# A change to a kernel

A Trainium2 kernel in Tile for eight cores. Each change is traced through the code before it is run; then its result is given, and at the end why.

## The inputs

From the reference program:

~~~python
kernel_name = 'mk_sandwich_d1_jaxref_r4_e4b3e1'
~~~

The reference program's inputs, by name, type and shape, before any split over the cores:

~~~text
L0_attn_x: bfloat16 [8, 512, 256]
L0_attn_W_qkv: bfloat16 [768, 256]
L0_attn_W_o: bfloat16 [256, 256]
L0_attn_W_LTM: bfloat16 [16, 16, 16]
L0_attn_V_gs: bfloat16 [16]
L0_attn_V_T0: bfloat16 [16]
L0_attn_beta_tau: bfloat16 [16]
L0_attn_beta_gm: bfloat16 [16]
L0_attn_C_ch: bfloat16 [16]
L0_attn_gamma: bfloat16 [16]
L0_attn_alpha_ppd: bfloat16 [1]
L0_attn_IC_threshold: bfloat16 [1]
L0_ffn_W_fc: bfloat16 [1024, 256]
L0_ffn_W_proj: bfloat16 [256, 1024]
~~~

## The kernel

This version passes the check below.

~~~python
import ml_dtypes
import numpy as np
from concourse import mybir
F32, F16, BF16 = mybir.dt.float32, mybir.dt.float16, mybir.dt.bfloat16
ALU = mybir.AluOpType
ACT = mybir.ActivationFunctionType
EPS = 1e-5
SCALE = 256.0
def input_shard_spec():
    eight = ("core_a", "core_b", "hbm")
    return {"L0_attn_x": (eight, None, None), "L0_ffn_W_fc": (eight, None), "L0_ffn_W_proj": (None, eight)}
def _spike_thresholds(beta=0.9, threshold=1.0, steps=5):
    f = np.float32
    def count(y):
        mem, n = f(0), 0
        for _ in range(steps):
            reset = f(1.0) if mem - f(threshold) > 0 else f(0.0)
            mem = f(f(f(beta) * mem) + y) - f(reset * f(threshold))
            n += int(mem - f(threshold) > 0)
        return n
    res = []
    for k in range(1, steps + 1):
        lo, hi = f(0), f(4)
        while True:
            mid = f((np.float64(lo) + np.float64(hi)) / 2)
            if mid <= lo or mid >= hi:
                break
            if count(mid) >= k:
                hi = mid
            else:
                lo = mid
        res.append(float(lo))
    return res
def _constants():
    p = np.arange(128)
    eye = np.eye(128)
    blk = (p[:, None] // 16 == p[None, :] // 16).astype(np.float64)
    perm = np.zeros((128, 128))
    perm[p, (p % 16) * 8 + p // 16] = 1
    ind = (p[:, None] % 16 == np.arange(16)[None, :]).astype(np.float64)
    mh = (p[:, None] // 16 == np.arange(8)[None, :]).astype(np.float64)
    sel = np.zeros((128, 4, 128))
    for g in range(2):
        sel[g * 8 + p % 8, g, p] = 1
        sel[g * 8 + p // 16, 2 + g, p] = 1
    cb = np.concatenate([eye, eye - blk / 16, blk / 16, perm, ind, mh], 1)
    dl, h = np.meshgrid(np.arange(4), np.arange(8), indexing="ij")
    me = ((p[:, None, None] // 8 % 4 == dl) & (p[:, None, None] % 8 == h)).reshape(128, 32)
    ch = np.concatenate([eye, np.repeat(me, 16, axis=1), mh], 1)
    cen = (np.eye(256) - 1 / 256).reshape(2, 128, 256).transpose(1, 0, 2).reshape(128, 512)
    return (cb.astype(ml_dtypes.bfloat16), sel[:16].reshape(16, 512).astype(ml_dtypes.bfloat16),
            ch.astype(np.float16), cen.astype(np.float16))
def kernel(tc, ins, outs):
    nc = tc.nc
    x_in, out = ins["L0_attn_x"], outs[0]
    theta = _spike_thresholds()
    cb_np, sel_np, ch_np, cen_np = _constants()
    cb_d = nc.inline_tensor(cb_np, name="const_bf")
    sel_d = nc.inline_tensor(sel_np, name="const_sel")
    ch_d = nc.inline_tensor(ch_np, name="const_fp")
    cen_d = nc.inline_tensor(cen_np, name="const_cen")
    v, s, pe, gp = nc.vector, nc.scalar, nc.tensor, nc.gpsimd
    E = mybir.EngineType
    with (
        tc.sbuf_pool(name="res", bufs=1) as res,
        tc.sbuf_pool(name="wk", bufs=3) as wk,
        tc.sbuf_pool(name="w2", bufs=2) as w2,
        tc.sbuf_pool(name="w4", bufs=4) as w4,
    ):
      with (
        tc.psum_pool(name="pev", bufs=2) as pev,
        tc.psum_pool(name="ps", bufs=2) as ps,
        tc.psum_pool(name="py", bufs=1) as py,
      ):
        s.preload_act_table_set("natural_log_exp_and_others")
        def T(shape, dt, name):
            return res.tile(shape, dt, name=name)
        def bank(name="sm", dt=F32, shape=None):
            return (py if name[0] == "y" else ps).tile([128] + list(shape or [512]), dt, name=name)
        def ev():
            return pev.tile([128, 2, 512], F32, name="ev")
        zz = T([128, 512], BF16, "zz")
        v.memset(zz[:], 0.0)
        xb = T([128, 4, 256], BF16, "xb")
        xv = x_in[:, :, :].rearrange("o (c j) d -> c (o j) d", j=4)
        wqkv = T([128, 6, 256], BF16, "wqkv")
        wqv = ins["L0_attn_W_qkv"][:, :].rearrange("(b p) d -> p b d", p=128)
        cb = T([128, cb_np.shape[1]], BF16, "cb")
        selt = T([16, 512], BF16, "selt")
        ch = T([128, ch_np.shape[1]], F16, "ch")
        cen = T([128, 2, 256], F16, "cen")
        wn = T([128, 2, 16], BF16, "wn")
        pr = [T([16, 4], BF16, f"pr{i}") for i in range(2)]
        wo = T([128, 2, 256], BF16, "wo")
        wfl = T([128, 4, 128], BF16, "wfl")
        def param(eng, i):
            n = ["V_gs", "V_T0", "beta_tau", "C_ch", "beta_gm", "gamma", "alpha_ppd", "IC_threshold"][i]
            src = ins["L0_attn_" + n][:].rearrange("(h o) -> h o", o=1)
            eng.dma_start(out=pr[i // 4][:, i % 4 : i % 4 + 1], in_=src if i < 6 else src.broadcast_to([16, 1]))
        nc.sync.dma_start(out=xb[:, 0:2], in_=xv[:, 0:2])
        s.dma_start(out=xb[:, 2:4], in_=xv[:, 2:4])
        gp.dma_start(out=wn[:], in_=ins["L0_attn_W_LTM"][:, :, :].rearrange("(g h) d e -> (h d) g e", g=2))
        nc.sync.dma_start(out=wqkv[:, 2:6], in_=wqv[:, 2:6])
        param(gp, 2)
        param(s, 0)
        nc.sync.dma_start(out=cb[:], in_=cb_d[:, :])
        param(gp, 3)
        param(s, 1)
        nc.sync.dma_start(out=selt[:], in_=sel_d[:, :])
        nc.sync.dma_start(out=ch[:], in_=ch_d[:, :])
        param(gp, 4)
        param(gp, 5)
        nc.sync.dma_start(out=wqkv[:, 0:2], in_=wqv[:, 0:2])
        param(nc.sync, 6)
        param(nc.sync, 7)
        nc.sync.dma_start(out=wfl[:, 0:2], in_=ins["L0_ffn_W_fc"][:, :].rearrange("p (b d) -> p b d", b=2))
        nc.sync.dma_start(out=wfl[:, 2:4], in_=ins["L0_ffn_W_proj"][:, :].rearrange("(b p) d -> p b d", p=128))
        nc.sync.dma_start(out=wo[:], in_=ins["L0_attn_W_o"][:, :].rearrange("(b p) d -> p b d", p=128))
        nc.sync.dma_start(out=cen[:], in_=cen_d[:, :].rearrange("p (k d) -> p k d", k=2))
        identb, mcen, j16, permc, ind, mhb = (
            cb[:, 0:128], cb[:, 128:256], cb[:, 256:384], cb[:, 384:512], cb[:, 512:528], cb[:, 528:536])
        sel = selt[:].rearrange("p (q m) -> p q m", q=4)
        identh, mexp, mhh = ch[:, 0:128], ch[:, 128:640], ch[:, 640:648]
        XR = T([128, 4, 2, 4, 4, 4, 8], F16, "XR")
        S = T([128, 8, 514], F16, "S")
        rd = T([128, 4, 2, 16], F16, "rd")
        rp = T([128, 5, 2, 16], F32, "rp")
        rc4 = T([128, 2, 4, 4, 128], F32, "rc4")
        every = [T([128, 8, 256], BF16, f"every{j}") for j in range(4)]
        mine = [T([128, 256], BF16, f"mine{j}") for j in range(4)]
        wfp = T([128, 4, 128], F16, "wfp")
        wfT8 = T([128, 8, 512], F16, "wfT8")
        cc_ctx = tc.collective(replica_groups=[list(range(8))], shared_outs=[e[:] for e in every] + [wfT8[:]], sems=5)
        cc = cc_ctx.__enter__()
        order = tc.manual_schedule(engines={E.PE, E.DVE, E.Activation, E.Pool})
        order.__enter__()
        gp.memset(S[:, :, 0:1], 0.0)
        gp.memset(rd[:, 3], 1.0)
        gp.memset(rp[:, 0], 1.0)
        def rstd_of(var, name, n, eps=EPS, scale=1.0):
            t = w2.tile([128, n], F32, name="ln_" + name)
            s.activation(t[:], var, ACT.Ln, bias=eps, scale=scale)
            r = w2.tile([128, n], F32, name="rs_" + name)
            s.activation(r[:], t[:], ACT.Exp, scale=-0.5)
            return r
        def warm(n):
            w = bank("y1")
            for _ in range(n):
                pe.matmul(w[:], zz[:, 0:128], zz[:], start=True, stop=True)
        warm(9)
        st1 = T([128, 4, 6], F32, "st1")
        mv1 = T([128, 4, 2], F32, "mv1")
        rs1 = [None, None]
        for h in range(2):
            for j in (2 * h, 2 * h + 1):
                v.bn_stats(st1[:, j, :], xb[:, j, :])
            for j in (2 * h, 2 * h + 1):
                v.bn_aggr(mv1[:, j, :], st1[:, j, :])
            rs1[h] = rstd_of(mv1[:, 2 * h : 2 * h + 2, 1], "l1", 2)
        wqT = T([128, 2, 256], F16, "wqT")
        wkT = T([128, 2, 256], F16, "wkT")
        wvT = T([128, 2, 2, 16, 8], F16, "wvT")
        tk = bank(shape=[2, 256])
        for kt in range(2):
            for g in range(2):
                pe.matmul(tk[:, kt, g * 128 : (g + 1) * 128], wqkv[:, 2 + g, kt * 128 : (kt + 1) * 128], mcen, start=True, stop=True)
        s.copy(wkT[:], tk[:])
        bd = T([128, 2, 8, 16], BF16, "bd")
        for g in range(2):
            gp.tensor_tensor(
                bd[:, g], mhb.unsqueeze(2).broadcast_to([128, 8, 16]), wn[:, g].unsqueeze(1).broadcast_to([128, 8, 16]), op=ALU.mult)
        gp.memset(XR[:].rearrange("p j g q l m h -> p (j g q l m h)").bitcast(mybir.dt.uint32), 0)
        xn = T([128, 4, 256], F16, "xn")
        xnT = T([128, 2, 4, 128], F16, "xnT")
        tps = []
        for h in range(2):
            tps.append(py.tile([128, 2, 2, 128], F16, name=f"y{h}"))
            for j in (2 * h, 2 * h + 1):
                v.tensor_scalar(xn[:, j, :], xb[:, j, :], mv1[:, j, 0:1], rs1[h][:, j % 2 : j % 2 + 1], op0=ALU.subtract, op1=ALU.mult)
                for kt in range(2):
                    pe.transpose(tps[h][:, kt, j % 2, :], xn[:, j, kt * 128 : (kt + 1) * 128], identh)
            s.copy(xnT[:, :, 2 * h : 2 * h + 2, :], tps[h][:])
            if h == 0:
                tv = bank(dt=BF16, shape=[4, 128])
                for kt in range(2):
                    for g in range(2):
                        pe.transpose(tv[:, kt * 2 + g, :], wqkv[:, 4 + g, kt * 128 : (kt + 1) * 128], identb)
        s.copy(wvT[:].rearrange("p k g d h -> p (k g) d h"), tv[:].rearrange("p k (h d) -> p k d h", h=8))
        nm1 = T([128, 4], F32, "nm1")
        mh32 = T([128, 8], F32, "mh32")
        gp.tensor_copy(mh32[:], mhb)
        def per_head(dst, t):
            for i in range(4):
                pe.matmul(dst[:, i // 2, (i % 2) * 8 : (i % 2) * 8 + 4], sel[:, i, :], t[:], start=True, stop=True)
        pv_ps = bank(shape=[6, 16])
        pe.matmul(pv_ps[:, 0:2, :], permc, wn[:], start=True, stop=True)
        for g in range(2):
            pe.matmul(pv_ps[:, 2 + g, :], bd[:, g].rearrange("p h e -> p (h e)"), ind, start=True, stop=True)
        per_head(pv_ps[:, 4:6, :], pr[0])
        pvs = T([128, 6, 16], F32, "pvs")
        v.tensor_copy(pvs[:, 0:4], pv_ps[:, 0:4])
        v.tensor_copy(pvs[:, 4:6].rearrange("p a (b i) -> p a b i", i=8)[:, :, :, 0:4], pv_ps[:, 4:6].rearrange("p a (b i) -> p a b i", i=8)[:, :, :, 0:4])
        pv = pvs[:, 0:4, :]
        prm = pvs[:, 4:6, :].rearrange("p a (b i) -> p (a b) i", i=8)
        def project(lhs, t):
            for kt in range(2):
                pe.matmul(t, lhs(kt), xnT[:, kt].rearrange("p j c -> p (j c)"), start=kt == 0, stop=kt == 1)
        q16 = [T([128, 512], F16, f"q16_{g}") for g in range(2)]
        k16 = [T([128, 512], F16, f"k16_{g}") for g in range(2)]
        v16 = [T([128, 512], F16, f"v16_{g}") for g in range(2)]
        qz = [T([128, 4, 128], F16, f"qz_{g}") for g in range(2)]
        ksq = [T([128, 512], BF16, f"ksq_{g}") for g in range(2)]
        kps = [None, None]
        def k_proj(g):
            kps[g] = bank(f"y{g}")
            project(lambda kt: wkT[:, kt, g * 128 : (g + 1) * 128], kps[g][:])
            s.activation(ksq[g][:], kps[g][:], ACT.Square)
        def v_proj(g):
            vp = bank()
            project(lambda kt: wvT[:, kt, g].rearrange("p d h -> p (d h)"), vp[:])
            return vp
        def q_proj(g):
            qp = bank()
            project(lambda kt: wqT[:, kt, g * 128 : (g + 1) * 128], qp[:])
            s.copy(q16[g][:], qp[:])
        def q_zero(g):
            gp.tensor_copy(qz[g][:].rearrange("p j c -> p (j c)"), q16[g][:])
            gp.memset(qz[g][:, :, 0:1], 0.0)
        def k_rstd(g):
            kv = bank()
            pe.matmul(kv[:], j16, ksq[g][:], start=True, stop=True)
            kl = w2.tile([128, 512], F32, name="kl")
            s.activation(kl[:], kv[:], ACT.Ln, bias=EPS)
            s.activation(kl[:], kl[:], ACT.Exp, scale=-0.5)
            return kl
        def k_norm(g, kl):
            v.tensor_tensor(k16[g][:], kps[g][:], kl[:], op=ALU.mult)
        def b16(ap):
            return ap.broadcast_to([128, 4, 16])
        def b2(i):
            return prm[:, 2:4, i : i + 1].broadcast_to([128, 2, 16])
        def bb(i):
            return prb[:, :, i : i + 1].broadcast_to([128, 2, 16])
        k_proj(0)
        dv = T([128, 4, 1], F32, "dv")
        v.tensor_tensor(dv[:], prm[:, :, 0:1], prm[:, :, 1:2], op=ALU.subtract)
        V4 = T([128, 4, 16], F32, "V4")
        v.tensor_tensor(V4[:], pv, b16(dv[:]), op=ALU.add)
        ab = T([128, 4, 16], F32, "ab")
        v.scalar_tensor_tensor(ab[:], V4[:], -1.0, V4[:], op0=ALU.mult, op1=ALU.max)
        s.activation(ab[:], ab[:], ACT.Exp, scale=-1.0)
        s.activation(ab[:], ab[:], ACT.Ln, bias=1.0)
        nbt = T([128, 4, 1], F32, "nbt")
        v.reciprocal(nbt[:], prm[:, :, 3:4])
        v.scalar_tensor_tensor(nbt[:], prm[:, :, 2:3], -1.0, nbt[:], op0=ALU.mult, op1=ALU.mult)
        wB = T([128, 2, 16], F16, "wB")
        XW = T([128, 2, 16, 8], F16, "XW")
        gp.tensor_scalar(wB[:], pv[:, 2:4, :], SCALE, None, op0=ALU.mult)
        gp.tensor_tensor(
            XW[:].rearrange("p g d h -> p (g d) h"), wB[:].rearrange("p g d -> p (g d)").unsqueeze(2).broadcast_to([128, 32, 8]),
            mhh.unsqueeze(1).broadcast_to([128, 32, 8]), op=ALU.mult)
        gp.tensor_scalar(nm1[:], mv1[:, :, 0], -1.0, None, op0=ALU.mult)
        vp0 = v_proj(0)
        v.tensor_copy(v16[0][:], vp0[:])
        kl0 = k_rstd(0)
        sp = T([128, 4, 16], F32, "sp")
        v.scalar_tensor_tensor(sp[:], V4[:], 0.0, ab[:], op0=ALU.max, op1=ALU.add)
        lnr = T([128, 4, 16], F32, "lnr")
        v.tensor_tensor(lnr[:], sp[:], b16(nbt[:]), op=ALU.mult)
        for j in range(3):
            s.activation(rd[:, j], lnr[:, 0:2], ACT.Exp, scale=float(3 - j))
        XE = T([128, 2, 4, 32, 16], F16, "XE")
        def build_xe(g, a, b):
            m = slice(a * 8, b * 8)
            n = (b - a) * 8
            v.tensor_tensor(
                XE[:, g, :, m],
                mexp.rearrange("p (m e) -> p m e", e=16)[:, m].unsqueeze(1).broadcast_to([128, 4, n, 16]),
                rd[:, :, g].unsqueeze(2).broadcast_to([128, 4, n, 16]),
                op=ALU.mult,
            )
        pb_ps = bank(shape=[2, 16])
        per_head(pb_ps, pr[1])
        prb = T([128, 2, 4], F32, "prb")
        v.tensor_copy(prb[:], pb_ps[:, 1].rearrange("p (b i) -> p b i", i=8)[:, :, 0:4])
        warm(6)
        sg = T([128, 2, 16], F32, "sg")
        v.tensor_tensor(sg[:], V4[:, 2:4], sp[:, 2:4], op=ALU.subtract)
        th = T([128, 2, 16], F32, "th")
        v.tensor_tensor(th[:], sp[:, 2:4], b2(2), op=ALU.mult)
        v.tensor_tensor(th[:], th[:], bb(3), op=ALU.subtract)
        v.tensor_tensor(th[:], th[:], bb(2), op=ALU.mult)
        v.tensor_single_scalar(th[:], th[:], 30.0, op=ALU.min)
        build_xe(0, 0, 1)
        s.activation(rp[:, 4], lnr[:, 2:4], ACT.Exp, scale=4.0)
        s.activation(sg[:], sg[:], ACT.Exp)
        s.activation(th[:], th[:], ACT.Exp, scale=2.0)
        for w in (1, 2, 3):
            s.activation(rp[:, w], lnr[:, 2:4], ACT.Exp, scale=float(w))
        def build_rc4(g, dl):
            src = rp[:, 4, g].rearrange("p (q l) -> p q l", l=4)[:, :, dl : dl + 1].broadcast_to([128, 4, 128])
            if g == 0:
                gp.tensor_copy(rc4[:, g, dl], src)
            else:
                s.copy(rc4[:, g, dl], src)
            gp.memset(rc4[:, g, dl, :, 0:1], 0.0)
        for dl in range(3):
            build_rc4(0, dl)
        tq = bank(dt=BF16, shape=[2, 256])
        for kt in range(2):
            for g in range(2):
                pe.transpose(tq[:, kt, g * 128 : (g + 1) * 128], wqkv[:, g, kt * 128 : (kt + 1) * 128], identb)
        k_norm(0, kl0)
        build_xe(0, 1, 4)
        y16 = [T([128, 512], F16, f"y16_{g}") for g in range(2)]
        ys, ves, Us, Gs, rs_, qks = [None] * 2, {}, {}, {}, {}, {}
        def expand(u):
            g, dl = divmod(u, 4)
            ves[u] = wk.tile([128, 4, 512], F16, name="ve")
            Us[u] = wk.tile([128, 4, 512], F16, name="U")
            for i in range(2):
                e = ev()
                for j in range(4):
                    for q in (2 * i, 2 * i + 1):
                        pe.matmul(
                            e[:, q % 2, j * 128 : (j + 1) * 128],
                            XE[q * 32 : (q + 1) * 32, g, j, dl * 8 : (dl + 1) * 8].rearrange("p h e -> p (h e)"),
                            v16[g][q * 32 : (q + 1) * 32, j * 128 : (j + 1) * 128],
                            start=True, stop=True)
                s.copy(ves[u][:, 2 * i : 2 * i + 2, :], e[:])
        def outer(u, i, eng):
            pair = slice(2 * i, 2 * i + 2)
            eng.tensor_tensor(
                Us[u][:, pair, :], ves[u][:, pair, :], k16[u // 4][:].unsqueeze(1).broadcast_to([128, 2, 512]), op=ALU.mult)
        def state_mm(u):
            P = bank()
            for j in range(4):
                pe.matmul(P[:].rearrange("p (q c) -> p q c", q=4), identh, Us[u][:, :, j * 128 : (j + 1) * 128], start=j == 0, stop=j == 3)
            return P
        def scan(u, P):
            g, dl = divmod(u, 4)
            v.tensor_tensor_scan(S[:, u, 1:513], rc4[:, g, dl].rearrange("p q c -> p (q c)"), P[:], 0.0, op0=ALU.mult, op1=ALU.add)
        def query(u):
            g = u // 4
            G = Gs[u] = wk.tile([128, 4, 4, 128], F16, name="G")
            v.tensor_tensor(
                G[:], S[:, u, 0:512].rearrange("p (q c) -> p q c", q=4).unsqueeze(2).broadcast_to([128, 4, 4, 128]),
                qz[g][:].unsqueeze(1).broadcast_to([128, 4, 4, 128]), op=ALU.mult)
        def lag_qk(g, l, eng):
            n = (4 - l) * 128
            qk = qks[g, l] = wk.tile([128, 512], F16, name="qk")
            eng.tensor_tensor(qk[:, 0:n], q16[g][:, l * 128 : 512], k16[g][:, 0:n], op=ALU.mult)
        def lag_z(g, l):
            n = (4 - l) * 128
            z = bank()
            pe.matmul(z[:, 0:n], XB[:, l, g].rearrange("p d h -> p (d h)"), qks[g, l][:, 0:n], start=True, stop=True)
            z16 = wk.tile([128, 512], F16, name="z16")
            s.copy(z16[:, 0:n], z[:, 0:n])
            rs_[g, l] = z16
        def lag_r(g, l):
            n = (4 - l) * 128
            r16 = wk.tile([128, 512], F16, name="r16")
            v.tensor_tensor(r16[:, 0:n], rs_[g, l][:, 0:n], v16[g][:, 0:n], op=ALU.mult)
            rs_[g, l] = r16
        def lag_acc(g, l):
            pe.matmul(ys[g][:, l * 128 : 512], identh, rs_[g, l][:, 0 : 512 - l * 128], start=False, stop=False, skip_group_check=True)
        def open_y(g):
            ys[g] = bank(f"y{g}")
            pe.matmul(ys[g][:], XW[:, g].rearrange("p d h -> p (d h)"), q16[g][:], start=True, stop=False, skip_group_check=True)
        def readout(u):
            g, dl = divmod(u, 4)
            for j in range(4):
                for q in range(4):
                    pe.matmul(
                        ys[g][q * 32 : (q + 1) * 32, j * 128 : (j + 1) * 128],
                        XR[:, j, g, q, dl].rearrange("p m h -> p (m h)"),
                        Gs[u][:, q, j, :], start=False, stop=dl == 3, skip_group_check=True)
        expand(0)
        warm(6)
        s.copy(wqT[:], tq[:])
        q_proj(0)
        q_zero(0)
        outer(0, 0, v)
        gb = T([128, 2, 1], F32, "gb")
        v.scalar_tensor_tensor(gb[:], prb[:, :, 0:1], SCALE, prb[:, :, 1:2], op0=ALU.mult, op1=ALU.mult)
        cf = T([128, 2, 16], F32, "cf")
        v.tensor_tensor(cf[:], sp[:, 2:4], sg[:], op=ALU.mult)
        v.tensor_scalar_add(th[:], th[:], 1.0)
        v.reciprocal(th[:], th[:])
        outer(0, 1, v)
        expand(1)
        v.tensor_scalar(th[:], th[:], -2.0, 1.0, op0=ALU.mult, op1=ALU.add)
        v.tensor_tensor(cf[:], cf[:], gb[:].broadcast_to([128, 2, 16]), op=ALU.mult)
        v.tensor_tensor(cf[:], cf[:], th[:], op=ALU.mult)
        CR = T([128, 5, 2, 16], F32, "CR")
        v.tensor_tensor(CR[:], rp[:], cf[:].unsqueeze(1).broadcast_to([128, 5, 2, 16]), op=ALU.mult)
        XB = T([128, 4, 2, 16, 8], F16, "XB")
        def build_xr():
            v.tensor_tensor(
                XR[:].rearrange("p j g q l m h -> p (j g q) (l m) h")[:, :, 0:16:5, :],
                CR[:, 1:5].rearrange("p w g (q l) -> p (w g q) l", l=4).unsqueeze(3).broadcast_to([128, 32, 4, 8]),
                mhh.unsqueeze(1).unsqueeze(1).broadcast_to([128, 32, 4, 8]), op=ALU.mult)
        def build_xb(hs):
            for h in hs:
                s.activation(
                    XB[:].rearrange("p l g d h -> p (l g d) h")[:, :, h], CR[:, 0:4].rearrange("p l g d -> p (l g d)"),
                    ACT.Copy, scale=mh32[:, h : h + 1])
        woT = T([128, 2, 256], F16, "woT")
        wop = T([128, 4, 16, 8], F16, "wop")
        def wo_t():
            to = bank(shape=[2, 256])
            for g in range(2):
                for b in range(2):
                    pe.matmul(to[:, g, :], wop[:, b * 2 + g].rearrange("p d h -> p (d h)"), cen[:, b, :], start=b == 0, stop=b == 1)
            s.copy(woT[:], to[:])
        def ffn_weights():
            tf = bank(dt=BF16, shape=[4, 128])
            for b in range(4):
                pe.transpose(tf[:, b, :], wfl[:, b, :], identb)
            s.copy(wfp[:], tf[:])
            inc = cc.remote_dma_broadcast_einops(
                wfT8[:], wfp[:].rearrange("p b f -> p (b f)"), remote_sem=cc.sems[4], repeat="R p f -> S p R f")
            cc.wait_inc(cc.sems[4], inc, acquire=[wfT8[:]])
        z_at = {2: [(0, 0)], 3: [(0, 1)], 4: [(0, 2), (0, 3)], 5: [(1, 0)], 6: [(1, 1), (1, 2), (1, 3)]}
        for u in range(8):
            P = state_mm(u)
            if u == 0:
                k_proj(1)
            scan(u, P)
            if u == 0:
                build_xr()
                build_xe(1, 0, 1)
            if u == 1:
                k_norm(1, kl1)
            if u < 7:
                outer(u + 1, 0, gp)
                outer(u + 1, 1, v)
            for gl in z_at.get(u - 1, ()):
                lag_r(*gl)
            query(u)
            if u == 0:
                build_xe(1, 1, 4)
            if u == 0:
                vp1 = v_proj(1)
                s.copy(v16[1][:], vp1[:])
                build_rc4(0, 3)
            for gl in z_at.get(u, ()):
                lag_z(*gl)
            for gl in z_at.get(u + 1, ()):
                lag_qk(*gl, gp)
            if u < 6:
                expand(u + 2)
            if u < 4:
                build_rc4(1, u)
            if u == 0:
                kl1 = k_rstd(1)
            if u == 1:
                q_proj(1)
                build_xb(range(8))
                open_y(0)
            if u == 2:
                q_zero(1)
                ffn_weights()
            if u == 4:
                gp.tensor_copy(wop[:], wo[:].rearrange("p b (g h d) -> p (b g) d h", g=2, h=8))
            if u == 5:
                open_y(1)
            if u == 6:
                wo_t()
            for gl in z_at.get(u - 1, ()):
                lag_acc(*gl)
            if u > 0:
                readout(u - 1)
            if u == 5:
                s.activation(y16[0][:], ys[0][:], ACT.Copy, scale=1.0 / SCALE)
        readout(7)
        for h in range(2):
            s.activation(y16[1][:, h * 256 : (h + 1) * 256], ys[1][:, h * 256 : (h + 1) * 256], ACT.Copy, scale=1.0 / SCALE)
        order.__exit__(None, None, None)
      with (
        tc.psum_pool(name="pa", bufs=4) as pa,
        tc.psum_pool(name="ph", bufs=2) as ph,
        tc.psum_pool(name="pb", bufs=2) as pb,
      ):
        order = tc.manual_schedule(engines={E.PE})
        order.__enter__()
        w8 = wfT8[:].rearrange("p r (b f) -> p r b f", b=4)
        st = [{} for _ in range(4)]
        def sumsq(src, name, bias=None):
            a = w4.tile([128, 1], F32, name="ss" + name)
            junk = w4.tile([128, 256], F16, name="junk")
            s.activation(junk[:], src, ACT.Square, bias=0.0 if bias is None else bias, accum_out=a[:])
            return a
        def t0(j):
            op = st[j]["op"] = pa.tile([128, 256], F32, name="pa")[:]
            for g in range(2):
                pe.matmul(op, y16[g][:, j * 128 : (j + 1) * 128], woT[:, g, :], start=g == 0, stop=g == 1)
            st[j]["rs"] = rstd_of(sumsq(op, "a")[:], f"a{j}", 1, scale=1 / 256)
        def t1(j):
            x2 = st[j]["x2"] = w4.tile([128, 256], F32, name="x2")
            v.scalar_tensor_tensor(x2[:], st[j]["op"], st[j]["rs"][:], xb[:, j, :], op0=ALU.mult, op1=ALU.add)
            st[j]["rsb"] = rstd_of(sumsq(x2[:], "b", nm1[:, j : j + 1])[:], f"b{j}", 1, scale=1 / 256)
        def t2(j):
            xf = w4.tile([128, 256], F16, name="xf")
            tp = pb.tile([128, 2, 256], F16, name="pb")[:, :, 0:128]
            v.tensor_scalar(xf[:], st[j]["x2"][:], mv1[:, j, 0:1], st[j]["rsb"][:], op0=ALU.subtract, op1=ALU.mult)
            for kt in range(2):
                pe.transpose(tp[:, kt, :], xf[:, kt * 128 : (kt + 1) * 128], identh)
            xfT = st[j]["xfT"] = w4.tile([128, 2, 128], F16, name="xfT")
            s.copy(xfT[:], tp)
        def t3(j):
            h16 = st[j]["h16"] = w4.tile([128, 8, 128], F16, name="h16")
            hr = w4.tile([128, 8, 128], F16, name="hr")
            for half in range(2):
                hp = ph.tile([128, 4, 128], F32, name="ph")
                sl = slice(4 * half, 4 * half + 4)
                for f in range(4):
                    for kt in range(2):
                        pe.matmul(hp[:, f, :], w8[:, 4 * half + f, kt, :], st[j]["xfT"][:, kt, :], start=kt == 0, stop=kt == 1)
                s.activation(hr[:, sl], hp[:], ACT.Relu)
                v.tensor_tensor(h16[:, sl], hr[:, sl], hr[:, sl], op=ALU.mult)
        def t4(j):
            yp = pb.tile([128, 2, 128], F32, name="pb")
            for dk in range(2):
                for f in range(8):
                    pe.matmul(yp[:, dk, :], w8[:, f, 2 + dk, :], st[j]["h16"][:, f, :], start=f == 0, stop=f == 7)
            yf = st[j]["yf"] = w4.tile([128, 256], F16, name="yf")
            s.copy(yf[:], yp[:].rearrange("p k c -> p (k c)"))
        def t5(j):
            cnt = st[j]["cnt"] = pa.tile([128, 256], F32, name="pa")[:]
            cmp = w4.tile([128, 5, 256], F16, name="cmp")
            acc = w4.tile([128, 2, 256], F16, name="acc")
            def spike(k):
                v.tensor_single_scalar(cmp[:, k], st[j]["yf"][:], theta[k], op=ALU.is_gt)
            spike(0)
            spike(1)
            gp.tensor_tensor(acc[:, 0], cmp[:, 0], cmp[:, 1], op=ALU.add)
            spike(2)
            spike(3)
            v.tensor_tensor(acc[:, 1], cmp[:, 2], cmp[:, 3], op=ALU.add)
            spike(4)
            for n, t in enumerate((acc[:, 1], cmp[:, 4], acc[:, 0])):
                for dk in range(2):
                    pe.matmul(cnt, t[:, dk * 128 : (dk + 1) * 128], cen[:, dk, :], start=n + dk == 0, stop=n + dk == 3)
        def t6(j):
            rsc = rstd_of(sumsq(st[j]["cnt"], "c")[:], f"c{j}", 1, eps=25.0 * EPS, scale=1 / 256)
            v.scalar_tensor_tensor(mine[j][:], st[j]["cnt"], rsc[:], st[j]["x2"][:], op0=ALU.mult, op1=ALU.add)
            st[j]["inc"] = cc.remote_dma_broadcast_einops(every[j][:], mine[j][:], remote_sem=cc.sems[j], repeat="R p f -> S p R f")
        for j in range(4):
            t0(j)
        w = ph.tile([128, 512], F32, name="ph")
        for _ in range(10):
            pe.matmul(w[:], zz[:, 0:128], zz[:], start=True, stop=True)
        stages = (t1, t2, t3, t4, t5, t6)
        for step in range(len(stages) + 3):
            for j in range(4):
                if 0 <= step - j < len(stages):
                    stages[step - j](j)
        order.__exit__(None, None, None)
        ov = out[:, :, :].rearrange("r (c j) d -> c j r d", j=4)
        for j in range(4):
            cc.wait_inc(cc.sems[j], st[j]["inc"], acquire=[every[j][:]])
        cc_ctx.__exit__(None, None, None)
        for j in range(4):
            nc.sync.dma_start(out=ov[:, j], in_=every[j][:])
~~~

## The check

Each version is built for the chip and then run in the instruction-level simulator with its race detector on. The run must end, and the outputs must be finite and agree with the reference within bounds. A version can fail by a data race, a semaphore race, a deadlock, NaN or inf, wrong values, a read of memory that it has not written, or a refusal by the build. The simulator fills memory that was never written with NaN and refuses most reads of bytes that still belong to an earlier tile. Tile gives a tile its slot at its first write; tiles of one tag take their slots in the order in which the code first writes them, while other ready work may be reordered; a deadlock over slots is found when the kernel is built. The race detector takes semaphore waits and drains, with what follows from them, as order. Queue order serves between TensorE's matmuls and transposes, except in the row-tile case below; on another engine it does not order a compute instruction's write after an earlier compute instruction's read, whatever the distance. It also counts as data races, when nothing orders them, two engines on one PSUM bank and 32-partition quadrant, reads included; two matmuls from different row tiles of one tiling mode into one bank and quadrant; and two Pool instructions in which different Q7 cores both read or both write the same 16 partitions, the cores being counted from each operand's start partition. A wait on an engine's compute instruction covers its earlier compute instructions. Most reads of SBUF or PSUM bytes last written under another tensor's name are refused, padding included.

## Change 1, to the kernel above

~~~diff
--- before.py
+++ after.py
@@ -69,14 +69,16 @@
     ):
       with (
         tc.psum_pool(name="pev", bufs=2) as pev,
-        tc.psum_pool(name="ps", bufs=2) as ps,
+        tc.psum_pool(name="pp", bufs=2) as pp,
+        tc.psum_pool(name="ps", bufs=1) as ps,
         tc.psum_pool(name="py", bufs=1) as py,
       ):
         s.preload_act_table_set("natural_log_exp_and_others")
         def T(shape, dt, name):
             return res.tile(shape, dt, name=name)
         def bank(name="sm", dt=F32, shape=None):
-            return (py if name[0] == "y" else ps).tile([128] + list(shape or [512]), dt, name=name)
+            pool = {"sm": ps, "P": pp, "y": py, "ev": pev}[name]
+            return pool.tile([128] + list(shape or [512]), dt, name=name)
         def ev():
             return pev.tile([128, 2, 512], F32, name="ev")
         zz = T([128, 512], BF16, "zz")
@@ -144,9 +146,9 @@
             s.activation(r[:], t[:], ACT.Exp, scale=-0.5)
             return r
         def warm(n):
-            w = bank("y1")
+            w = ev()
             for _ in range(n):
-                pe.matmul(w[:], zz[:, 0:128], zz[:], start=True, stop=True)
+                pe.matmul(w[:, 0], zz[:, 0:128], zz[:], start=True, stop=True)
         warm(9)
         st1 = T([128, 4, 6], F32, "st1")
         mv1 = T([128, 4, 2], F32, "mv1")
@@ -174,21 +176,19 @@
         xnT = T([128, 2, 4, 128], F16, "xnT")
         tps = []
         for h in range(2):
-            tps.append(py.tile([128, 2, 2, 128], F16, name=f"y{h}"))
+            tps.append(bank("P", F16, [2, 2, 128]))
             for j in (2 * h, 2 * h + 1):
                 v.tensor_scalar(xn[:, j, :], xb[:, j, :], mv1[:, j, 0:1], rs1[h][:, j % 2 : j % 2 + 1], op0=ALU.subtract, op1=ALU.mult)
                 for kt in range(2):
                     pe.transpose(tps[h][:, kt, j % 2, :], xn[:, j, kt * 128 : (kt + 1) * 128], identh)
             s.copy(xnT[:, :, 2 * h : 2 * h + 2, :], tps[h][:])
             if h == 0:
-                tv = bank(dt=BF16, shape=[4, 128])
+                tv = bank("ev", BF16, [4, 128])
                 for kt in range(2):
                     for g in range(2):
                         pe.transpose(tv[:, kt * 2 + g, :], wqkv[:, 4 + g, kt * 128 : (kt + 1) * 128], identb)
         s.copy(wvT[:].rearrange("p k g d h -> p (k g) d h"), tv[:].rearrange("p k (h d) -> p k d h", h=8))
         nm1 = T([128, 4], F32, "nm1")
-        mh32 = T([128, 8], F32, "mh32")
-        gp.tensor_copy(mh32[:], mhb)
         def per_head(dst, t):
             for i in range(4):
                 pe.matmul(dst[:, i // 2, (i % 2) * 8 : (i % 2) * 8 + 4], sel[:, i, :], t[:], start=True, stop=True)
@@ -212,27 +212,28 @@
         ksq = [T([128, 512], BF16, f"ksq_{g}") for g in range(2)]
         kps = [None, None]
         def k_proj(g):
-            kps[g] = bank(f"y{g}")
+            kps[g] = bank("y")
             project(lambda kt: wkT[:, kt, g * 128 : (g + 1) * 128], kps[g][:])
             s.activation(ksq[g][:], kps[g][:], ACT.Square)
-        def v_proj(g):
-            vp = bank()
+        def v_proj(g, name):
+            vp = bank(name)
             project(lambda kt: wvT[:, kt, g].rearrange("p d h -> p (d h)"), vp[:])
             return vp
-        def q_proj(g):
-            qp = bank()
+        def q_proj(g, name):
+            qp = bank(name)
             project(lambda kt: wqT[:, kt, g * 128 : (g + 1) * 128], qp[:])
             s.copy(q16[g][:], qp[:])
         def q_zero(g):
             gp.tensor_copy(qz[g][:].rearrange("p j c -> p (j c)"), q16[g][:])
             gp.memset(qz[g][:, :, 0:1], 0.0)
-        def k_rstd(g):
-            kv = bank()
+        def k_var(g, name):
+            kv = bank(name)
             pe.matmul(kv[:], j16, ksq[g][:], start=True, stop=True)
             kl = w2.tile([128, 512], F32, name="kl")
             s.activation(kl[:], kv[:], ACT.Ln, bias=EPS)
+            return kl
+        def k_exp(kl):
             s.activation(kl[:], kl[:], ACT.Exp, scale=-0.5)
-            return kl
         def k_norm(g, kl):
             v.tensor_tensor(k16[g][:], kps[g][:], kl[:], op=ALU.mult)
         def b16(ap):
@@ -260,15 +261,21 @@
             XW[:].rearrange("p g d h -> p (g d) h"), wB[:].rearrange("p g d -> p (g d)").unsqueeze(2).broadcast_to([128, 32, 8]),
             mhh.unsqueeze(1).broadcast_to([128, 32, 8]), op=ALU.mult)
         gp.tensor_scalar(nm1[:], mv1[:, :, 0], -1.0, None, op0=ALU.mult)
-        vp0 = v_proj(0)
+        vp0 = v_proj(0, "P")
+        tq = bank(dt=BF16, shape=[2, 256])
+        for kt in range(2):
+            for g in range(2):
+                pe.transpose(tq[:, kt, g * 128 : (g + 1) * 128], wqkv[:, g, kt * 128 : (kt + 1) * 128], identb)
         v.tensor_copy(v16[0][:], vp0[:])
-        kl0 = k_rstd(0)
+        v.tensor_copy(wqT[:], tq[:])
+        kl0 = k_var(0, "P")
         sp = T([128, 4, 16], F32, "sp")
         v.scalar_tensor_tensor(sp[:], V4[:], 0.0, ab[:], op0=ALU.max, op1=ALU.add)
         lnr = T([128, 4, 16], F32, "lnr")
         v.tensor_tensor(lnr[:], sp[:], b16(nbt[:]), op=ALU.mult)
         for j in range(3):
             s.activation(rd[:, j], lnr[:, 0:2], ACT.Exp, scale=float(3 - j))
+        k_exp(kl0)
         XE = T([128, 2, 4, 32, 16], F16, "XE")
         def build_xe(g, a, b):
             m = slice(a * 8, b * 8)
@@ -283,15 +290,15 @@
         per_head(pb_ps, pr[1])
         prb = T([128, 2, 4], F32, "prb")
         v.tensor_copy(prb[:], pb_ps[:, 1].rearrange("p (b i) -> p b i", i=8)[:, :, 0:4])
-        warm(6)
+        warm(3)
         sg = T([128, 2, 16], F32, "sg")
         v.tensor_tensor(sg[:], V4[:, 2:4], sp[:, 2:4], op=ALU.subtract)
         th = T([128, 2, 16], F32, "th")
         v.tensor_tensor(th[:], sp[:, 2:4], b2(2), op=ALU.mult)
         v.tensor_tensor(th[:], th[:], bb(3), op=ALU.subtract)
+        build_xe(0, 0, 1)
         v.tensor_tensor(th[:], th[:], bb(2), op=ALU.mult)
         v.tensor_single_scalar(th[:], th[:], 30.0, op=ALU.min)
-        build_xe(0, 0, 1)
         s.activation(rp[:, 4], lnr[:, 2:4], ACT.Exp, scale=4.0)
         s.activation(sg[:], sg[:], ACT.Exp)
         s.activation(th[:], th[:], ACT.Exp, scale=2.0)
@@ -304,12 +311,8 @@
             else:
                 s.copy(rc4[:, g, dl], src)
             gp.memset(rc4[:, g, dl, :, 0:1], 0.0)
-        for dl in range(3):
+        for dl in range(4):
             build_rc4(0, dl)
-        tq = bank(dt=BF16, shape=[2, 256])
-        for kt in range(2):
-            for g in range(2):
-                pe.transpose(tq[:, kt, g * 128 : (g + 1) * 128], wqkv[:, g, kt * 128 : (kt + 1) * 128], identb)
         k_norm(0, kl0)
         build_xe(0, 1, 4)
         y16 = [T([128, 512], F16, f"y16_{g}") for g in range(2)]
@@ -333,7 +336,7 @@
             eng.tensor_tensor(
                 Us[u][:, pair, :], ves[u][:, pair, :], k16[u // 4][:].unsqueeze(1).broadcast_to([128, 2, 512]), op=ALU.mult)
         def state_mm(u):
-            P = bank()
+            P = bank("P")
             for j in range(4):
                 pe.matmul(P[:].rearrange("p (q c) -> p q c", q=4), identh, Us[u][:, :, j * 128 : (j + 1) * 128], start=j == 0, stop=j == 3)
             return P
@@ -365,7 +368,7 @@
         def lag_acc(g, l):
             pe.matmul(ys[g][:, l * 128 : 512], identh, rs_[g, l][:, 0 : 512 - l * 128], start=False, stop=False, skip_group_check=True)
         def open_y(g):
-            ys[g] = bank(f"y{g}")
+            ys[g] = bank("y")
             pe.matmul(ys[g][:], XW[:, g].rearrange("p d h -> p (d h)"), q16[g][:], start=True, stop=False, skip_group_check=True)
         def readout(u):
             g, dl = divmod(u, 4)
@@ -376,10 +379,12 @@
                         XR[:, j, g, q, dl].rearrange("p m h -> p (m h)"),
                         Gs[u][:, q, j, :], start=False, stop=dl == 3, skip_group_check=True)
         expand(0)
-        warm(6)
-        s.copy(wqT[:], tq[:])
-        q_proj(0)
+        warm(3)
+        q_proj(0, "P")
         q_zero(0)
+        k_proj(1)
+        expand(1)
+        vp1 = v_proj(1, "sm")
         outer(0, 0, v)
         gb = T([128, 2, 1], F32, "gb")
         v.scalar_tensor_tensor(gb[:], prb[:, :, 0:1], SCALE, prb[:, :, 1:2], op0=ALU.mult, op1=ALU.mult)
@@ -388,23 +393,21 @@
         v.tensor_scalar_add(th[:], th[:], 1.0)
         v.reciprocal(th[:], th[:])
         outer(0, 1, v)
-        expand(1)
         v.tensor_scalar(th[:], th[:], -2.0, 1.0, op0=ALU.mult, op1=ALU.add)
         v.tensor_tensor(cf[:], cf[:], gb[:].broadcast_to([128, 2, 16]), op=ALU.mult)
         v.tensor_tensor(cf[:], cf[:], th[:], op=ALU.mult)
         CR = T([128, 5, 2, 16], F32, "CR")
         v.tensor_tensor(CR[:], rp[:], cf[:].unsqueeze(1).broadcast_to([128, 5, 2, 16]), op=ALU.mult)
         XB = T([128, 4, 2, 16, 8], F16, "XB")
+        gp.tensor_tensor(
+            XB[:].rearrange("p l g d h -> p (l g d) h"),
+            CR[:, 0:4].rearrange("p l g d -> p (l g d)").unsqueeze(2).broadcast_to([128, 128, 8]),
+            mhh.unsqueeze(1).broadcast_to([128, 128, 8]), op=ALU.mult)
         def build_xr():
             v.tensor_tensor(
                 XR[:].rearrange("p j g q l m h -> p (j g q) (l m) h")[:, :, 0:16:5, :],
                 CR[:, 1:5].rearrange("p w g (q l) -> p (w g q) l", l=4).unsqueeze(3).broadcast_to([128, 32, 4, 8]),
                 mhh.unsqueeze(1).unsqueeze(1).broadcast_to([128, 32, 4, 8]), op=ALU.mult)
-        def build_xb(hs):
-            for h in hs:
-                s.activation(
-                    XB[:].rearrange("p l g d h -> p (l g d) h")[:, :, h], CR[:, 0:4].rearrange("p l g d -> p (l g d)"),
-                    ACT.Copy, scale=mh32[:, h : h + 1])
         woT = T([128, 2, 256], F16, "woT")
         wop = T([128, 4, 16, 8], F16, "wop")
         def wo_t():
@@ -421,58 +424,63 @@
             inc = cc.remote_dma_broadcast_einops(
                 wfT8[:], wfp[:].rearrange("p b f -> p (b f)"), remote_sem=cc.sems[4], repeat="R p f -> S p R f")
             cc.wait_inc(cc.sems[4], inc, acquire=[wfT8[:]])
-        z_at = {2: [(0, 0)], 3: [(0, 1)], 4: [(0, 2), (0, 3)], 5: [(1, 0)], 6: [(1, 1), (1, 2), (1, 3)]}
+        z_at = {1: [(0, 0)], 2: [(0, 1)], 3: [(0, 2), (0, 3)], 4: [(1, 0), (1, 3)], 5: [(1, 1), (1, 2)]}
+        Ps = {0: state_mm(0)}
+        s.copy(v16[1][:], vp1[:])
+        expand(2)
+        kl1 = k_var(1, "sm")
+        outer(1, 0, v)
         for u in range(8):
-            P = state_mm(u)
+            if u < 7:
+                if u == 0:
+                    outer(1, 1, v)
+                Ps[u + 1] = state_mm(u + 1)
+            if u > 0:
+                for gl in z_at.get(u - 2, ()):
+                    lag_acc(*gl)
+            if u == 1:
+                k_exp(kl1)
+                k_norm(1, kl1)
+            scan(u, Ps[u])
             if u == 0:
-                k_proj(1)
-            scan(u, P)
-            if u == 0:
-                build_xr()
                 build_xe(1, 0, 1)
-            if u == 1:
-                k_norm(1, kl1)
-            if u < 7:
-                outer(u + 1, 0, gp)
-                outer(u + 1, 1, v)
+            if u < 6:
+                outer(u + 2, 0, gp)
+                outer(u + 2, 1, v)
             for gl in z_at.get(u - 1, ()):
                 lag_r(*gl)
             query(u)
             if u == 0:
+                build_xr()
                 build_xe(1, 1, 4)
-            if u == 0:
-                vp1 = v_proj(1)
-                s.copy(v16[1][:], vp1[:])
-                build_rc4(0, 3)
+            if u == 1:
+                open_y(0)
+            if 1 <= u <= 4:
+                readout(u - 1)
+            if u < 5:
+                expand(u + 3)
             for gl in z_at.get(u, ()):
                 lag_z(*gl)
             for gl in z_at.get(u + 1, ()):
                 lag_qk(*gl, gp)
-            if u < 6:
-                expand(u + 2)
-            if u < 4:
-                build_rc4(1, u)
             if u == 0:
-                kl1 = k_rstd(1)
+                q_proj(1, "sm")
             if u == 1:
-                q_proj(1)
-                build_xb(range(8))
-                open_y(0)
-            if u == 2:
                 q_zero(1)
                 ffn_weights()
+            if 2 <= u < 6:
+                build_rc4(1, u - 2)
             if u == 4:
                 gp.tensor_copy(wop[:], wo[:].rearrange("p b (g h d) -> p (b g) d h", g=2, h=8))
             if u == 5:
+                s.activation(y16[0][:], ys[0][:], ACT.Copy, scale=1.0 / SCALE)
+                wo_t()
                 open_y(1)
+                readout(4)
             if u == 6:
-                wo_t()
-            for gl in z_at.get(u - 1, ()):
-                lag_acc(*gl)
-            if u > 0:
-                readout(u - 1)
-            if u == 5:
-                s.activation(y16[0][:], ys[0][:], ACT.Copy, scale=1.0 / SCALE)
+                readout(5)
+            if u == 7:
+                readout(6)
         readout(7)
         for h in range(2):
             s.activation(y16[1][:, h * 256 : (h + 1) * 256], ys[1][:, h * 256 : (h + 1) * 256], ACT.Copy, scale=1.0 / SCALE)
@@ -502,12 +510,12 @@
             st[j]["rsb"] = rstd_of(sumsq(x2[:], "b", nm1[:, j : j + 1])[:], f"b{j}", 1, scale=1 / 256)
         def t2(j):
             xf = w4.tile([128, 256], F16, name="xf")
-            tp = pb.tile([128, 2, 256], F16, name="pb")[:, :, 0:128]
+            tp = pb.tile([128, 2, 128], F16, name="pb")
             v.tensor_scalar(xf[:], st[j]["x2"][:], mv1[:, j, 0:1], st[j]["rsb"][:], op0=ALU.subtract, op1=ALU.mult)
             for kt in range(2):
                 pe.transpose(tp[:, kt, :], xf[:, kt * 128 : (kt + 1) * 128], identh)
             xfT = st[j]["xfT"] = w4.tile([128, 2, 128], F16, name="xfT")
-            s.copy(xfT[:], tp)
+            v.tensor_copy(xfT[:], tp[:])
         def t3(j):
             h16 = st[j]["h16"] = w4.tile([128, 8, 128], F16, name="h16")
             hr = w4.tile([128, 8, 128], F16, name="hr")
@@ -518,12 +526,12 @@
                     for kt in range(2):
                         pe.matmul(hp[:, f, :], w8[:, 4 * half + f, kt, :], st[j]["xfT"][:, kt, :], start=kt == 0, stop=kt == 1)
                 s.activation(hr[:, sl], hp[:], ACT.Relu)
-                v.tensor_tensor(h16[:, sl], hr[:, sl], hr[:, sl], op=ALU.mult)
+                (v if half else gp).tensor_tensor(h16[:, sl], hr[:, sl], hr[:, sl], op=ALU.mult)
         def t4(j):
             yp = pb.tile([128, 2, 128], F32, name="pb")
             for dk in range(2):
-                for f in range(8):
-                    pe.matmul(yp[:, dk, :], w8[:, f, 2 + dk, :], st[j]["h16"][:, f, :], start=f == 0, stop=f == 7)
+                for n, f in enumerate((4, 5, 6, 7, 0, 1, 2, 3)):
+                    pe.matmul(yp[:, dk, :], w8[:, f, 2 + dk, :], st[j]["h16"][:, f, :], start=n == 0, stop=n == 7)
             yf = st[j]["yf"] = w4.tile([128, 256], F16, name="yf")
             s.copy(yf[:], yp[:].rearrange("p k c -> p (k c)"))
         def t5(j):
@@ -537,11 +545,12 @@
             gp.tensor_tensor(acc[:, 0], cmp[:, 0], cmp[:, 1], op=ALU.add)
             spike(2)
             spike(3)
+            spike(4)
             v.tensor_tensor(acc[:, 1], cmp[:, 2], cmp[:, 3], op=ALU.add)
-            spike(4)
-            for n, t in enumerate((acc[:, 1], cmp[:, 4], acc[:, 0])):
+            v.tensor_tensor(acc[:, 1], acc[:, 1], cmp[:, 4], op=ALU.add)
+            for n in (1, 0):
                 for dk in range(2):
-                    pe.matmul(cnt, t[:, dk * 128 : (dk + 1) * 128], cen[:, dk, :], start=n + dk == 0, stop=n + dk == 3)
+                    pe.matmul(cnt, acc[:, n, dk * 128 : (dk + 1) * 128], cen[:, dk, :], start=n == 1 and dk == 0, stop=n == 0 and dk == 1)
         def t6(j):
             rsc = rstd_of(sumsq(st[j]["cnt"], "c")[:], f"c{j}", 1, eps=25.0 * EPS, scale=1 / 256)
             v.scalar_tensor_tensor(mine[j][:], st[j]["cnt"], rsc[:], st[j]["x2"][:], op0=ALU.mult, op1=ALU.add)
@@ -551,11 +560,10 @@
         w = ph.tile([128, 512], F32, name="ph")
         for _ in range(10):
             pe.matmul(w[:], zz[:, 0:128], zz[:], start=True, stop=True)
-        stages = (t1, t2, t3, t4, t5, t6)
-        for step in range(len(stages) + 3):
-            for j in range(4):
-                if 0 <= step - j < len(stages):
-                    stages[step - j](j)
+        for f, j in (
+            (t1, 0), (t1, 1), (t2, 0), (t1, 2), (t2, 1), (t1, 3), (t3, 0), (t2, 2), (t3, 1), (t2, 3), (t4, 0), (t3, 2), (t4, 1),
+            (t5, 0), (t3, 3), (t6, 0), (t4, 2), (t5, 1), (t6, 1), (t4, 3), (t5, 2), (t6, 2), (t5, 3), (t6, 3)):
+            f(j)
         order.__exit__(None, None, None)
         ov = out[:, :, :].rearrange("r (c j) d -> c j r d", j=4)
         for j in range(4):
~~~

### Trace

1. The diff, hunk by hunk.
 - Pools: `ps` bufs 2→1, new `pp` with 2, `bank` picks a pool by name.
 - `warm` writes an `ev` tile.
 - `tps` move to tag `P`, `tv` to `ev`; `mh32` goes.
 - `k_proj` uses tag `y`; `k_rstd` is split into `k_var` and `k_exp`.
 - `tq` and the `wqT` copy move up, the copy onto DVE.
 - `build_xe(0, 0, 1)` moves; all four `build_rc4(0, dl)` run early.
 - `q_proj(0)`, `k_proj(1)`, `expand(1)`, `v_proj(1)` precede the loop.
 - `XB` is built by one Pool multiply.
 - The loop is rewritten with new `z_at` and `Ps`.
 - Tail: `tp` shape, DVE copy, Pool square, `t4` order, `t5` sum, a stage list.

2. PSUM space. Before: `ev` 2×2 banks, `sm` 2, `y0` and `y1` 1 each, 8 in all. After: `ev` 4, `P` 2, `sm` 1, `y` 1, again 8. The tail has `pa` 4, `ph` 2, `pb` 2. `tv` is 1 KiB in a 4 KiB slot. It fits.

3. Can the single `y` bank wait on itself? Its tiles in order: kps[0], kps[1], ys[0], ys[1].
 - kps[0]'s last reader is `k_norm(0, kl0)`, emitted before `expand(0)`; `k_proj(1)` follows `q_zero(0)`.
 - kps[1]'s last reader is `k_norm(1, kl1)` near the top of u=1; `open_y(0)` comes later in u=1.
 - ys[0]'s last reader is the `y16[0]` activation at u=5; `open_y(1)` follows it.
 Every release is emitted before the next first write, so the fixed order holds no cycle.

4. Tag `P`, two slots: tps[0], tps[1], vp0, kv, qp, Ps[0], Ps[1], and so on. vp0 needs tps[0]'s ACT copy; kv needs tps[1]'s; qp needs the `v16[0]` copy; Ps[0] needs the Ln of kv; Ps[1] needs the q16 copy. In the loop, `Ps[u + 1] = state_mm(u + 1)` takes the slot of Ps[u-1], whose `scan` belongs to the previous trip. At u=6, Ps[7] takes Ps[5]'s slot after scan(5). This closes.

5. Tag `sm`, one slot: tk, pv_ps, tq, pb_ps, vp1, kv, then qp at u=0, lag_z and tf at u=1, further lags, `to` at u=5. tq waits for the two pvs copies, pb_ps for `v.tensor_copy(wqT[:], tq[:])`, vp1 for the prb copy. kv for group 1 follows `s.copy(v16[1][:], vp1[:])`. Two lag_z calls in one trip each copy before the next begins. No holder is released by a later line.

6. Tag `ev`: warm(9) slot 0, tv slot 1, warm(3) slot 0, expand(0) slots 1 and 0, warm(3) slot 1, expand(1) slots 0 and 1. Two questions arise.
 - Do different row tiles now meet in one bank? Expand(0)'s second tile puts q=2 in slot 0, and expand(1) puts q=0 there. Between them is the ACT `s.copy` of the first tile: it waits for those matmuls, and the slot is handed on only after it. Ordered by semaphore.
 - Warm into slot 0, then q=2 matmuls, has no reader between. Warm uses all 128 rows, another tiling mode than the 32-row tiles. The Trainium skill's PSUM page limits the collision to different row tiles of one mode and has PSUM writes land in issue order. That closes it. The first expand matmul sets start, so the zeros do not matter.

7. Operands before reads. `XE`: dl=0 and dl=1..3 for g=0 precede expand(0). For g=1 both builds are in u=0, and expand(4) runs at u=1, with v16[1] copied before the loop. `k_exp(kl0)` precedes k_norm(0). k16[1] exists from u=1; its first reads are outer(4) at u=2 and lag_qk(1, 0) at u=3. q16[1] comes at u=0, qz[1] at u=1, query(4) at u=4. rc4 for g=1: dl 0..3 built at u=2..5; scan(4) to scan(7) read them at u=4..7, all later. `wop` comes at u=4, `wo_t` at u=5.

8. The rotating `wk` tags, three slots.
 - `ve`: expand(u+3) at trip u needs ve[u], consumed by outer(u), two trips earlier or before the loop.
 - `U`: outer(u+2) needs U[u-1], read by state_mm(u-1), emitted earlier.
 - `G`: G[u] is read by readout(u) one trip later, G[7] after the loop.
 - `qk`, `z16`, `r16`: at most two carried over, and readers are emitted before the next writers.
 All free in time.

9. Lag schedule by hand. (0,0): qk at u=0, z at 1, r at 2, acc at 3, after open_y(0) at 1. (0,2) and (0,3): z at 3, r at 4, acc at 5, before the y16[0] read lower in u=5. (1,0) and (1,3): acc at 6, after open_y(1) at 5. (1,1) and (1,2): z at 5, r at 6, acc at 7. Eight lags, each once. Readouts: 0..3 at u=1..4, 4, 5, 6 at u=5, 6, 7, then 7. Readout(3) sets stop before two accs, but the skill says the last-matmul flag has no effect on the bits. Sums are complete.

10. `XB` on Pool: CR and mhh are SBUF tiles, both views are [128, 128, 8], and mhh is 1 only for h = p // 16, as mh32 was. CR is written by DVE earlier; lag_z first reads XB at u=1. No name still uses mh32. XR is built in u=0, before readout(0) at u=1.

11. The tail. The list gives every j its t1 to t6 in order, and t6 for 0, 1, 2, 3. `tp` is fully written by two transposes and read whole by DVE, which may read 2-byte PSUM. The Pool square touches hr and h16 only, both SBUF. t4 starts at n=0 and stops at n=7, covering all eight f. In t5, acc[:, 1] gains cmp 4, at most 3, exact in F16; the four matmuls start at n=1, dk=0 and stop at n=0, dk=1. `cnt` takes an `op` slot, whose readers end in t1.

12. `ffn_weights` at u=1: each core sends before its own wait, sems[4] is used once, and tf takes `sm` after lag_z(0,0)'s copy. No new increment meets that wait.

13. Weighing: no fault has been followed to a failure. The riskiest new access is expand's row-tiled writes into `ev` slots that held other row tiles or warm data; the ACT copy `s.copy(ves[u][:, 2 * i : 2 * i + 2, :], e[:])` with the slot handover, and the differing tiling mode of warm, close it. The forecast is a pass.

Verdict before the run: it passes the check (chance of passing: 86 in 100).

### Result

The version passed the check.

## Why change 1 passed

A near version deadlocked:

~~~text
concourse.bass_interp.DeadlockException: Deadlock detected!
Tile sm_491 (needed by I-492, InstMatmult from kernel.py::207) is waiting for a slot of tag 'sm' (without tag= or offset=, a tile's tag is its name) of pool 'ps' (bufs=1); all of that tag's slots are held by sm_454.
If the tiles on a line above must be live at the same time, raise bufs= for their tag or give some of them another tag.
Core 0, ins I-493, InstMatmult from kernel.py::207 deadlocked waiting for instruction I-492, InstMatmult from kernel.py::207 to start in instruction I-493
[cut]
~~~

From that version to this one:

~~~diff
--- before.py
+++ after.py
@@ -337,5 +337,5 @@
                 Us[u][:, pair, :], ves[u][:, pair, :], k16[u // 4][:].unsqueeze(1).broadcast_to([128, 2, 512]), op=ALU.mult)
         def state_mm(u):
-            P = bank()
+            P = bank("P")
             for j in range(4):
                 pe.matmul(P[:].rearrange("p (q c) -> p q c", q=4), identh, Us[u][:, :, j * 128 : (j + 1) * 128], start=j == 0, stop=j == 3)
~~~

The place where it could most easily have broken is `P = bank("P")` in `state_mm`. `Ps[u + 1] = state_mm(u + 1)` now runs a trip before `scan(u + 1)`, so a state tile stays live across all the work between.

The near version took that tile from `sm`, with one slot. In trip 0, `Ps[1]` held the slot when `q_proj(1, "sm")` asked for it. Only `scan(1, Ps[1])` frees it. On DVE's fixed order that scan stands behind `k_norm(1, kl1)`, which needs `k_exp(kl1)`. On ACT, `k_exp(kl1)` stands behind `s.copy(q16[g][:], qp[:])`, which needs the blocked projection. That is a cycle.

The message names the tag and a matmul. Counting tiles and instructions from `sm_454` as `Ps[1]`, through `expand(3)` and one `lag_qk`, puts `qp` at `sm_491` and its matmuls at I-492 and I-493, the numbers in the message.

With `P`, `qp` waits only for earlier `sm` readers, and `Ps[u + 1]` only for `qp` of group 0 or for `Ps[u - 1]`, scanned a trip before. The rule, that a slot's release must not depend on work behind the next first write when the tag has no other slot to give it, comes from the message and the code.

On a chip. No chip run of this version is shown, and a pass in the simulator leaves that open.

The trace in hindsight. The forecast was right. Steps 4 and 5 decided it: step 4 gives `Ps[u + 1]` the slot of `Ps[u - 1]`, and step 5 finds every holder of `sm` released by an earlier line. Step 13 called the `ev` row tiles the riskiest access. The near run broke instead on the tag of `state_mm`, which step 4 had closed.

Step 8 is false in one detail: "consumed by outer(u), two trips earlier or before the loop". For u=1, `outer(1, 1, v)` runs inside trip 0, one trip before `expand(4)`. The slot is still free in time.

The pass settles the doubts of steps 6 and 9 for the simulator only.

To carry over. When a change issues a producer one trip early under a fixed engine order, follow its tile's tag to the next first write, and check that, if the tag has no other slot to give that write, the releasing reader does not stand, on any engine, behind work that needs that write.
